# A change to a kernel

A Trainium2 kernel in raw Bass. Each change is traced through the code before it is run; then its result is given, and at the end why.

## The inputs

From the reference program:

~~~python
kernel_name = 'mk_seq_postln_d1_jaxref_r4_0c1eed'
~~~

The reference program's inputs, by name, type and shape:

~~~text
L0_attn_x: float32 [2, 2048, 256]
L0_attn_Wd: float32 [256, 256]
L0_attn_bd: float32 [256]
L0_attn_Wi: float32 [256, 256]
L0_attn_bi: float32 [256]
L0_attn_gamma: float32 [256]
L0_attn_beta: float32 [256]
L0_ffn_Wg: float32 [8, 256]
L0_ffn_routing_bias: float32 [8]
L0_ffn_W1: float32 [8, 682, 256]
L0_ffn_W2: float32 [8, 682, 256]
L0_ffn_W3: float32 [8, 256, 682]
L0_ffn_Ws1: float32 [682, 256]
L0_ffn_Ws2: float32 [682, 256]
L0_ffn_Ws3: float32 [256, 682]
~~~

## The kernel

This version passes the check below. Parts that the changes do not touch are left out, as marked.

~~~python
from contextlib import ExitStack
import numpy as np
import concourse.bass as bass
from concourse import mybir
P = 128
ALU = mybir.AluOpType
ACT = mybir.ActivationFunctionType
F32 = mybir.dt.float32
F16 = mybir.dt.float16
U32 = mybir.dt.uint32
AX_X = mybir.AxisListType.X
I32 = mybir.dt.int32
# ... lines 13 to 15 left out
TB = 256
JB = TB // P
XS = 16.0
WS = 64.0
def dims(H, D):
    full = H // P
    rem = H - full * P
    return full, rem, D // P
class Tally:
    def __init__(self, eng, sem, per_turn=0, turn=0):
        self.eng, self.sem, self.base, self.n = eng, sem, turn * per_turn, 0
    def add(self, ins):
        self.n += 1
        return ins.then_inc(self.sem, 1)
    def wait(self):
        self.eng.wait_ge(self.sem, self.base + self.n)
def build(nc, xT, x_tok, small, wpack, out):
    E1 = wpack.shape[0]
    E = E1 - 1
    K = 4
    N, D = x_tok.shape
    B = 2
    H = 682
    FC, REM, KD = dims(H, D)
    NC = FC + 1
    NT = N // P
    NSTEP = N // TT
    AHEAD = 2
    EARLY = NSTEP - AHEAD
    NS = N // TB
    S1 = 9
    S2 = NS - S1
    NR = K * N // TB + E
    MW = KD * (2 * FC + 1) * P
    DW = NC * D
    HVS = 4
    SLOTS = 3
    GS = 2
# ... lines 54 to 59 stand in the diff
    PAST = -3.0e38
    EARLY_TILES = NT - JT
    EARLY_CHOSEN = 8
    OG, OB, OR, OC, OGW = 0, D, 2 * D, 2 * D + E, 2 * D + E + 4
    OW = OGW + KD * E
    SM = OW + 2 * KD * D
    NG = K * N // P + E
    assert small.shape[1] == SM and KD == 2 and B == 2 and JB == 2 and NG * P < BIG
    assert HVS == 4 and NC == 6
    assert NT < FIELD and NR < FIELD and (NG + 1) * FIELD ** 2 < 1 << 24
    OWN = [[], [0, 1], [2], [3], [4], [], [5, 6]]
    EXTRA = [0, 2, 2, 3, 2, 0, 0]
    assert OWN[-1]
    assert len(EXTRA) == S2 and sum(EXTRA) == S1 and sorted(sum(OWN, [])) == list(range(S2))
    RW = D + E
    xs = nc.dram_tensor("rows_by_place", [NG * P, RW], F32, kind="Internal").ap()
    xs_values = xs[:, 0:D].bitcast(F16)
    ctx = ExitStack()
    with ctx:
        def sb(name, shape, dt):
            return ctx.enter_context(nc.sbuf_tensor(name, shape, dt))
        def sem(name):
            return ctx.enter_context(nc.semaphore(name))
# ... lines 83 to 88 left out
        y = y_sum[:, :, 0:D]
        y_rows = sb("y_rows", [P, NT, RW], F32)
        y_values = y_rows[:, :, 0:D].bitcast(F16)
        y_hl = y_values.rearrange("p n (s d) -> p n s d", s=2)
        y_weights = y_rows[:, :, D:RW]
        work = sb("work", [P, 13, KD * TT], F32)
        def kt(n):
            return work[:, n, :].rearrange("p (k t) -> p k t", k=KD)
        def jd(n):
            return work[:, n, :].rearrange("p (j d) -> p j d", j=JT)
        xt, dec, inj, st, u, zr = ([v(2 * n + b) for b in range(B)]
                                   for n, v in enumerate((kt, kt, kt, kt, jd, jd)))
        yT = kt(12)
        SETW = (MW + DW) // (KD * TT) + 1
        assert 2 * SETW <= 10
        neg_half = sb("neg_half", [P, JT], F32)
        start_state = sb("start_state", [P, 1], F32)
        half_beta = sb("half_beta", [P, D], F32)
        stat = sb("stat", [P, 8, 6], F32)
        mv1 = [sb(f"mv1{b}", [P, JT, 2], F32) for b in range(B)]
        mv2 = [sb(f"mv2{b}", [P, JT, 2], F32) for b in range(B)]
        ve = sb("ve", [P, JT], F32)
        rs1 = [sb(f"rs1{b}", [P, JT], F32) for b in range(B)]
        rs2 = [sb(f"rs2{b}", [P, JT], F32) for b in range(B)]
        nm2 = sb("nm2", [P, JT], F32)
        nb2 = [sb(f"nb2{b}", [P, JT], F32) for b in range(B)]
        gate_room = sb("gate_room", [P, NT, GW], F32)
        gate = gate_room[:, :, 0:E]
        chosen = sb("chosen", [P, NT, GW], F32)
        top = sb("top", [P, NT, 8], F32)
        best = sb("best", [P, NT, 8], F32)
        ex = sb("ex", [P, NT, E], F32)
# ... lines 121 to 136 left out
        stage = sb("stage", [P, MW + DW], F32)
        wshared = sb("wshared", [P, 2 * (MW + DW)], F16)
        def weight_set(flat):
            return (flat[:, 0:2 * MW].rearrange("p (s n) -> p s n", s=2),
                    flat[:, 2 * MW:2 * (MW + DW)].rearrange("p (s n) -> p s n", s=2))
        wa, w3 = zip(*[weight_set(f) for f in
                       [work[:, w * SETW:(w + 1) * SETW, :].rearrange("p n f -> p (n f)").bitcast(F16)
                        for w in range(2)] + [wshared]])
        SH = 2
        xb = ([sb(f"xb{n}", [P, 2 * KD, TB], F16) for n in range(2)]
              + [sb(f"xb_odd{n}", [P, 2 * KD, TB], F16) for n in range(2)]
              + [sb(f"xb_half{n}", [P, 2 * KD, P], F16) for n in range(2)])
        sil = sb("sil", [P, SLOTS, TB], F32)
        g32 = sb("g32", [P, SLOTS, TB], F32)
        g_hi = sb("g_hi", [P, NC, TB], F16)
        g_lo = sb("g_lo", [P, FC, TB], F16)
        eb = sb("eb", [P, JB, D], F32)
# ... lines 154 to 161 left out
        psA = ctx.enter_context(nc.psum_tensor("psA", [P, 4, 512], F32))
        psB = ctx.enter_context(nc.psum_tensor("psB", [P, 2, 512], F32))
        psC = ctx.enter_context(nc.psum_tensor("psC", [P, 2, 512], F32))
# ... lines 165 to 171 left out
        consts_ready = sem("consts_ready")
        pool_steps = sem("pool_steps")
        convert_steps = sem("convert_steps")
# ... lines 175 to 181 left out
        shared_low_ready = sem("shared_low_ready")
# ... lines 183 to 196 left out
        logits_ready = sem("logits_ready")
        shifted_ready = sem("shifted_ready")
        exps_ready = sem("exps_ready")
        early_steps = sem("early_steps")
        route_steps = sem("route_steps")
        mask_ready = sem("mask_ready")
        ranks_ready = sem("ranks_ready")
        blocks_ready = sem("blocks_ready")
        places_ready = sem("places_ready")
        pad_places_ready = sem("pad_places_ready")
        payload_ready = sem("payload_ready")
        scattered = [[sem(f"scattered{k}_{i}") for i in range(2)] for k in range(K)]
        pads_written = [sem(f"pads_written{e}") for e in range(E)]
# ... lines 210 to 222 stand in the diff
        rows_stored = sem("rows_stored")
        rows_gathered = [sem(f"rows_gathered{q}") for q in range(GS)]
        lot_ready = sem("lot_ready")
        norm_steps = sem("norm_steps")
        groups_normed = sem("groups_normed")
        out_stored = sem("out_stored")
        block = ctx.enter_context(nc.Block())
        gamma = sm[:, OG:OG + D]
        beta = sm[:, OB:OB + D]
        rb = sm[:, OR:OR + E]
        bd = sm[:, OC:OC + 2]
# ... lines 234 to 240 stand in the diff
        UP_PIECES = 4
        def parts_of(w, a, m):
            return [(wa[w][:, i, a:a + m] if a < MW else w3[w][:, i, a - MW:a - MW + m]) for i in range(2)]
        def whole(a, m):
            return m if a + m < MW + DW else m - D
        def tok(s):
            return (s % B) * (N // B) + s // B * TT
        def counted(eng, sem_, value):
            eng.wait_ge(sem_, value)
            eng.sem_inc(passed, 1)
        def one_row(ap, t):
            return ap[:, bass.ds(t, 1), :].rearrange("p a d -> p (a d)")
        def one(ap, t):
# ... lines 254 to 274 left out
        def expert_blocks(eng, w, row, run):
            full, half, first, group = row
            turns = eng.snap((full + 1) >> 1)
            def rows_from(n):
                return None if group is None else group + JB * n
            with eng.If(full > 0):
                with eng.Fori(0, turns) as i:
                    run(TB, first + 2 * i, rows_from(2 * i), 2 * w)
                    left = eng.snap(full - 2 * i)
                    with eng.If(left > 1):
                        run(TB, first + (2 * i + 1), rows_from(2 * i + 1), 2 * w + 1)
            with eng.If(half > 0):
                run(P, eng.snap(first + full), None if group is None else eng.snap(group + JB * full), 4 + w)
        def blocks_until(eng, e):
            full, half, first, _ = expert_row(eng, e)
            return eng.snap(eng.snap(first + full) + half)
# ... lines 291 to 296 left out
        def experts(eng, run, first=None):
            with eng.Fori(0, E // 2) as p:
                pair = pair_rows(eng, p)
                for w in range(2):
                    if first:
                        first(2 * p + w)
                    expert_blocks(eng, w, pair[w], lambda T, b, group, slot: run(w, T, b, group, slot))
        @block.sync
        def _(sp):
            sp.dma_start(sm[:, OW:SM], small[:, OW:SM]).then_inc(wdi_loaded, 16)
            spare = K * N
            def fill_spare():
                sp.wait_ge(consts_ready, NCONST)
# ... lines 310 to 320 left out
            def load_shared(b, i, slot):
# ... lines 322 to 325 left out
                sp.sem_inc(xb_loaded, 16)
# ... lines 327 to 330 left out
            def fill_residual(s):
                if s >= B:
                    sp.wait_ge(first_normed, s - B + 1)
                sp.dma_start(u[s % B], half_beta[:, :].unsqueeze(1).to_broadcast([P, JT, D]))\
# ... lines 335 to 358 left out
            def load_rows(T, b, group, slot):
                room_for(S1 + b)
                J = T // P
                for j in range(J):
                    r0 = nc.s_assert_within(sp.snap((group + j) * P), 0, (NG - 1) * P)
                    sp.dma_start_transpose(out=xb[slot][:, :, j * P:(j + 1) * P], in_=xs_values[bass.ds(r0, P), :])\
                        .then_inc(xb_loaded, 16)
                if J < JB:
                    sp.sem_inc(xb_loaded, 16)
                counted(sp, down_read, S1 + b)
                r0 = nc.s_assert_within(sp.snap(group * P), 0, (NG - J) * P)
                sp.dma_start(row_weights[slot][:, :, :],
                             xs[bass.ds(r0, T), D:RW].rearrange("(j p) e -> p j e", p=P)).then_inc(xb_loaded, 16)
# ... lines 372 to 381 left out
        def _(pool):
            pool.memset(ident[:, :], 0.0).then_inc(bases_written, 1)
            pool.memset(tri[:, :], 1.0).then_inc(bases_written, 1)
            pool.memset(seg[:, :, :], 1.0).then_inc(bases_written, 1)
            pool.wait_ge(bases_written, 3)
            pool.affine_select(out=ident[:, :], in_=ident[:, :], compare_op=ALU.not_equal, fill=1.0, base=0,
                               pattern=[[-1, P]], channel_multiplier=1).then_inc(consts_ready, 1)
            pool.affine_select(out=tri[:, :], in_=tri[:, :], compare_op=ALU.is_gt, fill=0.0, base=0,
                               pattern=[[1, P]], channel_multiplier=-1).then_inc(consts_ready, 1)
            pool.memset(seg[:, :, 0:1], 0.0).then_inc(consts_ready, 1)
            pool.memset(ones[:, :], 1.0).then_inc(consts_ready, 1)
            pool.memset(one8[:, :], 1.0).then_inc(consts_ready, 1)
            pool.memset(zeros[:, :], 0.0).then_inc(consts_ready, 1)
            pool.memset(neg_half[:, :], -0.5).then_inc(consts_ready, 1)
# ... lines 396 to 402 stand in the diff
                      allow_small_or_imprecise_dtypes=True).then_inc(consts_ready, 1)
            pool.sem_inc(down_read, 1)
            pool.sem_inc(gated_ready, HVS)
            pool.sem_inc(gated_low_ready, SLOTS)
            pool.sem_inc(rows_stored, 16)
            pool.wait_ge(small_loaded, 16)
            pool.wait_ge(consts_ready, NCONST)
            t = Tally(pool, pool_steps)
            def rstd1(s):
                b = s % B
                pool.wait_ge(moments1_ready, s + 1)
                t.add(pool.tensor_scalar(ve[:, :], mv1[b][:, :, 1], 4.0, 4.0 * LN_EPS, ALU.mult, ALU.add))
                t.wait()
                pool.tensor_tensor(rs1[b][:, :], ve[:, :], neg_half[:, :], ALU.pow).then_inc(rstd1_ready, 1)
            def rstd2(s):
# ... lines 418 to 422 left out
                t.add(pool.tensor_scalar(ve[:, :], mv2[b][:, :, 1], 1.0, LN_EPS / 4.0, ALU.mult, ALU.add))
                t.add(pool.tensor_scalar(nm2[:, :], mv2[b][:, :, 0], -1.0, 1.0, ALU.mult, ALU.mult))
                t.wait()
                t.add(pool.tensor_tensor(rs2[b][:, :], ve[:, :], neg_half[:, :], ALU.pow))
                t.wait()
                pool.tensor_tensor(nb2[b][:, :], nm2[:, :], rs2[b][:, :], ALU.mult).then_inc(rstd2_ready, 1)
            def add_x(s):
                b = s % B
                pool.wait_ge(u_filled[b], 16 * (s // B) + 16)
                pool.dma_start(u[b], x_tok[tok(s):tok(s) + TT, :].rearrange("(j p) d -> p j d", p=P),
                               accum_op=ALU.add).then_inc(x_loaded[b], 16)
            def fetch(n):
                pool.dma_start(stage[:, :], wpack[n]).then_inc(weights_loaded, 16)
            def high_part(t, w, a, m):
                t.add(pool.tensor_scalar(parts_of(w, a, m)[0], stage[:, a:a + m], WS, 1.0, ALU.mult, ALU.mult))
                t.add(pool.tensor_scalar(stage[:, a:a + m], stage[:, a:a + m], WS, 1.0, ALU.mult, ALU.mult))
# ... lines 439 to 449 stand in the diff
            add_x(1)
            for s in steps:
                rstd1(s)
                if B <= s + 1 < NSTEP:
# ... lines 454 to 460 stand in the diff
                if i == 0:
                    pool.wait_ge(weights_loaded, 16 * n + 16)
                if i % 2 == 0:
                    high_part(t, w, a, m)
                else:
                    t.wait()
                    low_part(t, w, a, m)
                if i == 2 * len(pieces) - 1:
# ... lines 469 to 475 stand in the diff
                    convert_step(t, n, w, i)
# ... lines 477 to 485 stand in the diff
            def pad_rows(e):
                pool.indirect_dma_start(
                    out=xs, out_offset=bass.IndirectOffsetOnAxis(ap=pad_at[:, e:e + 1], axis=0),
                    in_=zeros[:, :], in_offset=None, bounds_check=NG * P - 1, oob_is_err=False)\
                    .then_inc(pads_written[e], 16)
            def scatter(k, overlapped=0, beside=None):
                for n in range(NT):
                    if n > 1 and (n < overlapped or overlapped and n % 2 == 0):
                        pool.wait_ge(scattered[k][n % 2], 16 * (n // 2))
                    if n > 0 and (n >= overlapped and (n % 2 == 0 or not overlapped)):
                        pool.wait_ge(scattered[k][(n - 1) % 2], 16 * ((n - 1) // 2 + 1))
                    pool.indirect_dma_start(
                        out=xs, out_offset=bass.IndirectOffsetOnAxis(ap=place[:, k, n:n + 1], axis=0),
                        in_=y_rows[:, n, :], in_offset=None).then_inc(scattered[k][n % 2], 16)
                    if beside:
                        beside(n)
            def convert_beside(e, first, fetched):
                t = conversion(e + 1)
                def step(n):
                    if n == first and e >= 2:
                        counted(pool, down_ready, blocks_until(pool, e - 2) + S1)
                    if 0 <= n - first < 2 * len(pieces):
                        convert_step(t, e + 1, e % 2, n - first)
                    if n == fetched:
                        fetch(e + 2)
                return step
# ... lines 512 to 518 stand in the diff
            scatter(1, 0, convert_beside(1, 5, 20))
            pad_rows(1)
            pool.wait_ge(pads_written[1], 16)
            scatter(2)
            pad_rows(2)
            pool.wait_ge(pads_written[2], 16)
            scatter(3, 0, convert_beside(2, 1, 16))
            for e in range(3, E):
                pool.wait_ge(pads_written[e - 1], 16)
                pad_rows(e)
            turn = [0]
            def gather(k, n):
                m = turn[0]
# ... lines 532 to 556 left out
        def _(act):
            act.wait_ge(small_loaded, 16)
            def acts(s, ms=range(KD)):
# ... lines 560 to 562 left out
                for m in ms:
                    act.wait_ge(products_ready, 4 * s + 2 * m + 1)
                    act.activation(dec[b][:, m, :], psA[:, 2 * m, :], ACT.Sigmoid, bias=bd[:, m:m + 1])\
                        .then_inc(products_read, 1)
                    act.wait_ge(products_ready, 4 * s + 2 * m + 2)
                    act.activation(inj[b][:, m, :], psA[:, 2 * m + 1, :], ACT.Identity, bias=bi[:, m:m + 1])\
                        .then_inc(products_read, 1)
            def normed(s):
# ... lines 571 to 573 left out
                for j in range(JT):
                    last = act.activation(y[:, g0 + j, :], zr[b][:, j, :], ACT.Identity,
                                          scale=rs2[b][:, j:j + 1], bias=nb2[b][:, j:j + 1])
                last.then_inc(y_ready, 1)
                act.wait_ge(y_ready, s + 1)
                act.activation(y_hl[:, g0:g0 + JT, 0, :], y[:, g0:g0 + JT, :], ACT.Copy, scale=XS)\
                    .then_inc(y_high_ready, 1)
            def turned(s):
                act.wait_ge(yT_turned, s + 1)
                act.activation(yT, psC[:, :, :], ACT.Copy).then_inc(yT_ready, 1)
            def shared_high(i):
                a, m = pieces[i]
                if i == 0:
                    act.wait_ge(weights_loaded, 16)
                act.activation(parts_of(SH, a, m)[0], stage[:, a:a + m], ACT.Copy, scale=WS)\
# ... lines 589 to 591 left out
            for s in steps:
                if s:
                    normed(s - 1)
                if s + AHEAD < NSTEP:
                    acts(s + AHEAD, [0])
                if s:
                    turned(s - 1)
                if s + AHEAD < NSTEP:
                    acts(s + AHEAD, [1])
                if s < len(pieces):
                    shared_high(s)
            def last_rows():
                normed(NSTEP - 1)
                turned(NSTEP - 1)
            def ffn_block(g, T=TB, ahead=None, beside=None):
# ... lines 607 to 620 stand in the diff
                if ahead:
                    ahead()
                for c in range(first, NC):
                    if beside:
                        beside(c - 1)
                    if ahead:
                        high(c - first)
                        silu(c)
                    else:
                        silu(c)
                        high(c - first)
                for c in range(NC - first, NC):
                    high(c)
            def expert_rows(e, T, b, group, slot):
                ffn_block(b + S1, T)
# ... lines 636 to 638 left out
                J = T // P
                for j in range(J):
                    last = act.activation(eb[:, j, :], psB[:, j, 0:D], ACT.Copy,
                                          scale=row_weights[slot][:, j, e:e + 1])
                last.then_inc(down_read, 1)
                act.wait_ge(down_read, b + S1 + 2)
                r0 = nc.s_assert_within(act.snap(group * P), 0, (NG - J) * P)
                act.dma_start(xs[bass.ds(r0, T), 0:D].rearrange("(j p) d -> p j d", p=P), eb[:, 0:J, :])\
                    .then_inc(rows_stored, 16)
            def first_high(i):
                a, m = pieces[i]
# ... lines 650 to 652 left out
                act.activation(parts_of(0, a, m)[0], stage[:, a:a + m], ACT.Copy, scale=WS)\
# ... lines 654 to 663 left out
            for e in range(E):
                expert_blocks(act, e % 2, expert_row(act, e),
                              lambda T, b, group, slot: expert_rows(e, T, b, group, slot))
# ... lines 667 to 675 left out
            def store(lot):
                act.wait_ge(groups_normed, JB * sum(len(FINISH[i]) for i in LOTS[:lot + 1]))
                pairs = FINISH[LOTS[lot]]
                for run in [[q for q in pairs if q >= S1], [q for q in pairs if q < S1]]:
                    if run:
                        q, m = run[0], len(run)
                        act.dma_start(out[q * TB:(q + m) * TB, :].rearrange("(j p) d -> p j d", p=P),
# ... lines 683 to 694 left out
        def _(pe):
            pe.wait_ge(wdi_loaded, 16)
            def products(s, ms=range(KD)):
                b = s % B
                pe.wait_ge(xT_loaded[b], 16 * (s // B) + 16)
                for m in ms:
                    for w in range(2):
# ... lines 702 to 704 left out
                        for k in range(KD):
                            last = pe.matmul(psA[:, q, :], wdi[:, w, k, m * P:(m + 1) * P], xt[b][:, k, :],
                                             start=(k == 0), stop=(k == KD - 1))
                        last.then_inc(products_ready, 1)
            def states(s):
                b = s % B
                pe.wait_ge(states_ready, 2 * s + 2)
                for h in range(2):
                    if s:
                        pe.wait_ge(states_read, 2 * (s - 1) + h + 1)
                    for j in range(2):
                        for m in range(KD):
                            t0 = (2 * h + j) * P
                            last = pe.transpose(psB[:, h, j * D + m * P:j * D + (m + 1) * P],
                                                st[b][:, m, t0:t0 + P], ident[:, :])
                    last.then_inc(states_turned, 1)
            def y_turned(s):
# ... lines 722 to 725 left out
                for k in range(KD):
                    for j in range(JT):
                        last = pe.transpose(psC[:, k, j * P:(j + 1) * P], y[:, g0 + j, k * P:(k + 1) * P], ident[:, :])
                last.then_inc(yT_turned, 1)
            def gates(s):
                pe.wait_ge(yT_ready, s + 1)
                for j in range(JT):
                    for k in range(KD):
                        last = pe.matmul(psC[:, 0, j * E:(j + 1) * E], yT[:, k, j * P:(j + 1) * P],
                                         wg[:, k * E:(k + 1) * E], start=(k == 0), stop=(k == KD - 1))
                last.then_inc(logits_summed, 1)
# ... lines 737 to 741 left out
            def up(w, g, chunks, T=TB, slot=0):
                W = wa[w][:, :, :].rearrange("p s (k c n) -> p s k c n", k=KD, n=P)
                def side(dst, ci):
                    for k in range(KD):
                        for n, (ws, xs_) in enumerate([(0, 0), (0, 1), (1, 0)]):
                            last = pe.matmul(dst, W[:, ws, k, ci, :], xb[slot][:, KD * xs_ + k, 0:T],
                                             start=(k == 0 and n == 0), stop=(k == KD - 1 and n == 2))
                    return last
                pe.wait_ge(xb_loaded, 48 * g + 48)
                for c in chunks:
                    before = c - 4 if c >= 4 else (c + 4 if c + 4 < NC else c) - NC
                    pe.wait_ge(gated_ready, NC * g + before + 1 + HVS)
                    last = side(psA[:, c % HVS, 0:T], 2 * c)
                    if c < FC:
                        last = side(psA[:, c % HVS, TB:TB + T], 2 * c + 1)
                    last.then_inc(up_ready, 1)
            def down(w, g, T=TB):
                W3 = w3[w][:, :, :].rearrange("p s (c d) -> p s c d", d=D)
# ... lines 760 to 765 stand in the diff
                            for n, (a, ws) in enumerate([(g_hi, 0), (g_hi, 1), (g_lo, 0)]):
# ... lines 767 to 776 stand in the diff
                if between:
                    between()
                down(w, g, T)
            products(0)
            products(1, [0])
            pe.wait_ge(small_loaded, 16)
            pe.wait_ge(consts_ready, NCONST)
            states(0)
            products(1, [1])
            for s in steps:
                if s == EARLY:
                    pe.wait_ge(products_read, 4 * NSTEP)
                if s + AHEAD < NSTEP:
                    products(s + AHEAD, [0])
                if s:
                    y_turned(s - 1)
                if s + AHEAD < NSTEP:
                    products(s + AHEAD, [1])
                if s:
                    gates(s - 1)
                if s + 1 < NSTEP:
                    states(s + 1)
                if s == EARLY:
                    pe.wait_ge(shared_low_ready, UP_PIECES)
                    up(SH, 0, [0, 1], slot=early_slot(0))
                if s == EARLY + 1:
                    up(SH, 0, [2, 3], slot=early_slot(0))
            y_turned(NSTEP - 1)
# ... lines 805 to 818 stand in the diff
            r = blocks_until(pe, E - 1)
            for i in range(S1, NS):
                ffn_block(SH, r + i, slot=late_slot(i))
        @block.vector
        def _(dve):
            dve.wait_ge(small_loaded, 16)
            dve.wait_ge(consts_ready, NCONST)
            t = Tally(dve, dve_steps)
            def scan(s, m):
                b = s % B
                dve.wait_ge(products_read, 4 * s + 2 * m + 2)
                if m == 0 and s >= B:
                    dve.wait_ge(states_turned, 2 * (s - B) + 2)
                before = st[b][:, m, TT - 1:TT] if s >= B else start_state[:, :]
                if s >= B:
                    dve.wait_ge(states_ready, 2 * (s - B) + m + 1)
                dve.tensor_tensor_scan(st[b][:, m, :], dec[b][:, m, :], inj[b][:, m, :], before,
                                       ALU.mult, ALU.add).then_inc(states_ready, 1)
            def first_norm(s):
                b = s % B
                for j in range(JT):
                    if j % 2 == 0:
                        dve.wait_ge(states_turned, 2 * s + j // 2 + 1)
                    ins = dve.bn_stats(stat[:, j, :], psB[:, j // 2, (j % 2) * D:(j % 2 + 1) * D])
# ... lines 843 to 850 left out
                for j in range(JT):
                    ins = dve.scalar_tensor_tensor(zr[b][:, j, :], psB[:, j // 2, (j % 2) * D:(j % 2 + 1) * D],
                                                   mv1[b][:, j, 0:1], gamma, ALU.subtract, ALU.mult)
# ... lines 854 to 862 left out
                for j in range(JT):
                    ins = dve.scalar_tensor_tensor(zr[b][:, j, :], zr[b][:, j, :], rs1[b][:, j:j + 1], u[b][:, j, :],
                                                   ALU.mult, ALU.add)
# ... lines 866 to 870 left out
                    ins = dve.bn_stats(stat[:, JT + j, :], zr[b][:, j, :])
                t.add(ins)
                t.wait()
                for j in range(JT):
                    ins = dve.bn_aggr(mv2[b][:, j, :], stat[:, JT + j, :])
                ins.then_inc(moments2_ready, 1)
            def low_rows(s):
                g0 = tok(s) // P
                dve.wait_ge(y_high_ready, s + 1)
                dve.scalar_tensor_tensor(y_hl[:, g0:g0 + JT, 1, :], y[:, g0:g0 + JT, :], XS,
                                         y_hl[:, g0:g0 + JT, 0, :], ALU.mult, ALU.subtract).then_inc(y_low_ready, 1)
            def shared_low(i):
                a, m = pieces[i]
# ... lines 884 to 894 stand in the diff
                dve.tensor_tensor(gate[:, g0:g0 + JT, :], psC[:, 0, 0:JT * E].rearrange("p (t e) -> p t e", e=E),
                                  rb.unsqueeze(1).to_broadcast([P, JT, E]), ALU.add).then_inc(logits_ready, 1)
            ngroup, nfull, nblock, upto, b_upto, start, limit, tail = (cnt[:, n, :] for n in range(8))
            flat = "p e t -> p (e t)"
            def largest(lo, hi):
                for n in range(lo, hi):
                    ins = dve.max(top[:, n, :], gate[:, n, :])
                t.add(ins)
                t.wait()
                t.add(dve.tensor_copy(best[:, lo:hi, 0:K], top[:, lo:hi, 0:K]))
                t.wait()
            def choose(lo, hi):
                for n in range(lo, hi):
# ... lines 908 to 920 left out
            def shift():
                dve.tensor_tensor(ex[:, :, :], gate[:, :, :], top[:, :, 0:1].to_broadcast([P, NT, E]), ALU.subtract)\
                    .then_inc(shifted_ready, 1)
            def weigh():
                dve.wait_ge(exps_ready, 1)
                t.add(dve.tensor_tensor(ex[:, :, :], ex[:, :, :], mask_h[:, :, :], ALU.mult))
# ... lines 927 to 931 left out
                dve.scalar_tensor_tensor(y_weights, ex[:, :, :], 1.0 / WS,
                                         es[:, :].unsqueeze(2).to_broadcast([P, NT, E]), ALU.mult, ALU.mult)\
                    .then_inc(payload_ready, 1)
            def count():
# ... lines 936 to 939 left out
                t.add(dve.tensor_tensor_scan(inc[:, :, :].rearrange(flat), seg[:, :, :].rearrange(flat),
                                             tot[:, :, :].rearrange(flat), 0.0, ALU.mult, ALU.add))
                t.wait()
                t.add(dve.tensor_scalar(cnt_i[:, 0, :], inc[:, :, NT - 1], 1.0, P - 1.0, ALU.mult, ALU.add))
# ... lines 944 to 949 left out
                t.add(dve.tensor_tensor_scan(upto, one8[:, :], ngroup, 0.0, ALU.mult, ALU.add))
                t.wait()
                t.add(dve.tensor_tensor(start, upto, ngroup, ALU.subtract))
                t.add(dve.tensor_tensor(inc[:, :, :], tot[:, :, :], inc[:, :, :], ALU.subtract))
                t.wait()
            def sizes():
# ... lines 956 to 961 left out
                t.add(dve.tensor_tensor(nblock, ngroup, nfull, ALU.subtract))
                t.wait()
                t.add(dve.tensor_tensor_scan(b_upto, one8[:, :], nblock, 0.0, ALU.mult, ALU.add))
                t.wait()
                t.add(dve.tensor_tensor(b_upto, b_upto, nblock, ALU.subtract))
                t.wait()
                both = ngroup.rearrange("p (q w) -> p q w", w=2)
                t.add(dve.scalar_tensor_tensor(pair_n[:, :], both[:, :, 1], float(FIELD), both[:, :, 0],
                                               ALU.mult, ALU.add))
                t.add(dve.scalar_tensor_tensor(nblock, start, float(FIELD), b_upto, ALU.mult, ALU.add))
                t.wait()
                t.add(dve.scalar_tensor_tensor(pairs[:, :], pair_n[:, :], float(FIELD),
                                               b_upto.rearrange("p (q w) -> p q w", w=2)[:, :, 0],
                                               ALU.mult, ALU.add))
                t.wait()
                dve.scalar_tensor_tensor(blocks[:, :], nblock, float(FIELD), ngroup, ALU.mult, ALU.add)\
                    .then_inc(blocks_ready, 1)
            def places():
                t.add(dve.scalar_tensor_tensor(inc[:, :, :], start.unsqueeze(2).to_broadcast([P, E, NT]), -float(P),
                                               inc[:, :, :], ALU.mult, ALU.add))
                t.wait()
                t.add(dve.tensor_tensor(key[:, :, :], inc[:, :, :].rearrange("p e t -> p t e"),
                                        psC[:, 1, 0:NT * E].rearrange("p (t e) -> p t e", e=E), ALU.subtract))
                t.wait()
                t.add(dve.scalar_tensor_tensor(key[:, :, :], key[:, :, :], BIG, mask_h[:, :, :], ALU.add, ALU.mult))
# ... lines 987 to 991 left out
                dve.tensor_scalar(place[:, :, :], top[:, :, 0:K].rearrange("p t k -> p k t"), -1.0, BIG,
                                  ALU.mult, ALU.add).then_inc(places_ready, 1)
            def pads():
                t.add(dve.scalar_tensor_tensor(tail, start, float(P), cnt_i[:, 0, :], ALU.mult, ALU.add))
                t.add(dve.tensor_scalar(limit, upto, float(P), None, ALU.mult))
                t.wait()
                t.add(dve.tensor_tensor(pad[:, :], tail, iota_r[:, :].to_broadcast([P, E]), ALU.add))
                t.wait()
                t.add(dve.tensor_scalar(pad[:, :], pad[:, :], 1.0 - P, None, ALU.add))
                t.wait()
                t.add(dve.tensor_tensor(pad2[:, :], pad[:, :], limit, ALU.is_ge))
                t.wait()
                dve.scalar_tensor_tensor(pad_at[:, :], pad2[:, :], BIG, pad[:, :], ALU.mult, ALU.add)\
                    .then_inc(pad_places_ready, 1)
            def first_low(i):
                a, m = pieces[i]
# ... lines 1008 to 1036 stand in the diff
                        beside()
                    if c in (3, 5) and later is not None:
                        first_low(later + (c == 5))
                    if c:
                        low(c - 1)
                low(NC - 1)
            def add_shared(g, i):
                dve.wait_ge(down_ready, g + 1)
                for j in range(JB):
                    n = i * JB + j
                    ins = dve.scalar_tensor_tensor(one(y, n), psB[:, j, 0:D], 1.0 / WS, one(y, n), ALU.mult, ALU.add)
                ins.then_inc(down_read, 1)
            t = Tally(dve, dve_steps)
            for s, m in ((0, 0), (0, 1), (1, 0)):
                scan(s, m)
            for s in steps:
# ... lines 1053 to 1057 left out
                if 1 <= s <= len(pieces):
                    shared_low(s - 1)
            logits(NSTEP - 2)
            early = Tally(dve, early_steps)
            late = Tally(dve, route_steps)
# ... lines 1063 to 1087 left out
            experts(dve, lambda w, T, b, group, slot: ffn_block(b + S1, T))
            r = blocks_until(dve, E - 1)
            t = Tally(dve, norm_steps)
            def finish(lot, pairs):
# ... lines 1092 to 1108 left out
                t.add(dve.tensor_scalar(r_.bitcast(I32), a.bitcast(I32), -1.0, float(0x5f3759df), ALU.mult, ALU.add))
                for _ in range(3):
                    t.wait()
                    t.add(dve.tensor_tensor(a, r_, r_, ALU.mult))
                    t.wait()
                    t.add(dve.scalar_tensor_tensor(a, a, -0.5, v, ALU.mult, ALU.mult))
                    t.wait()
                    t.add(dve.scalar_tensor_tensor(r_, a, 1.5, r_, ALU.add, ALU.mult))
                t.wait()
                dve.scalar_tensor_tensor(nb[:, 0:m], mean, -1.0, r_, ALU.mult, ALU.mult).then_inc(lot_ready, 1)
# ... lines 1119 to 1133 left out
def pack(a):
    x = np.asarray(a["L0_attn_x"])
    B, T, D = x.shape
    x_tok = np.ascontiguousarray(x.reshape(B * T, D))
    xT = np.ascontiguousarray(x_tok.T.reshape(D // P, P, B * T).transpose(1, 0, 2))
    def cols(v):
        return np.asarray(v).reshape(D // P, P).T
    def rows(m):
        m = np.asarray(m)
        return m.reshape(D // P, P, -1).transpose(1, 0, 2).reshape(P, -1)
    small = np.concatenate(
        [np.broadcast_to(np.asarray(a[f"L0_attn_{n}"])[None], (P, D)) for n in ("gamma", "beta")]
        + [np.broadcast_to(np.asarray(a["L0_ffn_routing_bias"])[None], (P, a["L0_ffn_routing_bias"].shape[0]))]
        + [cols(a["L0_attn_bd"]), cols(a["L0_attn_bi"]), rows(np.asarray(a["L0_ffn_Wg"]).T)]
        + [rows(a["L0_attn_Wd"]), rows(a["L0_attn_Wi"])], axis=1)
    W1 = np.concatenate([np.asarray(a["L0_ffn_Ws1"])[None], np.asarray(a["L0_ffn_W1"])])
    W2 = np.concatenate([np.asarray(a["L0_ffn_Ws2"])[None], np.asarray(a["L0_ffn_W2"])])
    W3 = np.concatenate([np.asarray(a["L0_ffn_Ws3"])[None], np.asarray(a["L0_ffn_W3"])])
    E1, H, _ = W1.shape
    FC, REM, KD = dims(H, D)
    up = np.zeros((E1, P, KD, 2 * FC + 1, P), W1.dtype)
# ... lines 1155 to 1166 stand in the diff
    import concourse.bacc as bacc
    from concourse.bass_utils import run_bass_kernel_spmd
    arrays = pack(inputs)
    nc = bacc.Bacc("TRN2", target_bir_lowering=False, num_devices=1)
    args = [nc.dram_tensor(n, v.shape, mybir.dt.from_np(v.dtype), kind="ExternalInput").ap()
            for n, v in arrays.items()]
    out = nc.dram_tensor("out", arrays["x_tok"].shape, F32, kind="ExternalOutput").ap()
    build(nc, *args, out)
    r = run_bass_kernel_spmd(nc, [arrays], core_ids=[0])
    return r.results[0]["out"].reshape(inputs["L0_attn_x"].shape)
~~~

## The check

Each version is built for the chip and then run in the instruction-level simulator with its race detector on. The run must end, and the outputs must be finite and agree with the reference within bounds. A version can fail by a data race, a semaphore race, a deadlock, NaN or inf, wrong values, a read of memory that it has not written, or a refusal by the build. The simulator fills memory that was never written with NaN and refuses most reads of bytes that still belong to an earlier tile.

## Change 1, to the kernel above

~~~diff
--- before.py
+++ after.py
@@ -54,6 +54,9 @@
     FIELD_BITS = 7
     FIELD = 1 << FIELD_BITS
     R2 = 64
+    Q = 32
+    QV = REM - Q
+    MIXED = [(0, Q + 2 * QV), (R2, R2 + Q)]
     BIG = 32768.0
     GW = E + K
     CHOSEN = 3.0e38
@@ -210,13 +213,14 @@
         weight_set_ready = sem("weight_set_ready")
         first_high_ready = sem("first_high_ready")
         first_low_ready = sem("first_low_ready")
-        sets_cleared = sem("sets_cleared")
+        sets_free = sem("sets_free")
         xb_loaded = sem("xb_loaded")
         spare_filled = sem("spare_filled")
         up_ready = sem("up_ready")
         silu_ready = sem("silu_ready")
         gated_ready = sem("gated_ready")
         gated_high_ready = sem("gated_high_ready")
+        high_doubled = sem("high_doubled")
         gated_low_ready = sem("gated_low_ready")
         down_ready = sem("down_ready")
         down_read = sem("down_read")
@@ -234,7 +238,7 @@
         bi = sm[:, OC + 2:OC + 4]
         wg = sm[:, OGW:OGW + KD * E]
         wdi = sm[:, OW:OW + 2 * KD * D].rearrange("p (w k e) -> p w k e", w=2, k=KD)
-        NCONST = 14
+        NCONST = 13
         steps = range(NSTEP)
         MP = MW // 4
         pieces = [(a * MP, MP) for a in range(4)] + [(MW, DW // 2), (MW + DW // 2, DW // 2)]
@@ -396,7 +400,6 @@
             pool.memset(start_state[:, :], 0.0).then_inc(consts_ready, 1)
             pool.memset(y_sum[:, :, D:RW], 0.0).then_inc(consts_ready, 1)
             pool.memset(g_hi[:, :, :], 0.0).then_inc(consts_ready, 1)
-            pool.memset(w3[SH][:, 1, FC * D:DW], 0.0).then_inc(consts_ready, 1)
             pool.memset(gate_room[:, :, E:GW], PAST).then_inc(consts_ready, 1)
             pool.memset(best[:, :, K:8], PAST).then_inc(consts_ready, 1)
             pool.iota(iota_r[:, :], pattern=[[P, 1]], base=0, channel_multiplier=1,
@@ -439,11 +442,11 @@
             def low_part(t, w, a, m):
                 hi, lo = parts_of(w, a, m)
                 full = whole(a, m)
-                t.add(pool.tensor_tensor(lo[:, 0:full], stage[:, a:a + full], hi[:, 0:full], ALU.subtract))
+                t.add(pool.tensor_tensor(lo, stage[:, a:a + m], hi, ALU.subtract))
                 if full < m:
                     t.wait()
-                    t.add(pool.tensor_tensor(lo[0:R2, full:m], stage[0:R2, a + full:a + m], hi[0:R2, full:m],
-                                             ALU.subtract))
+                    for r, end in MIXED:
+                        t.add(pool.tensor_scalar(lo[r:end, full:m], hi[r:end, full:m], 1.0, 1.0, ALU.mult, ALU.mult))
             fetch(0)
             pool.tensor_scalar(half_beta[:, :], beta, 0.5, 1.0, ALU.mult, ALU.mult).then_inc(half_beta_ready, 1)
             add_x(0)
@@ -454,7 +457,7 @@
                     add_x(s + 1)
                 rstd2(s)
                 if s == len(pieces):
-                    pool.wait_ge(shared_low_ready, len(pieces) + 1)
+                    pool.wait_ge(shared_low_ready, len(pieces) + len(MIXED))
                     fetch(1)
             def convert_step(t, n, w, i):
                 a, m = pieces[i // 2]
@@ -469,7 +472,7 @@
                     t.wait()
                     pool.sem_inc(weight_set_ready, 1)
             def conversion(n):
-                return Tally(pool, convert_steps, 3 * len(pieces) + 1, n - 2)
+                return Tally(pool, convert_steps, 3 * len(pieces) + len(MIXED), n - 2)
             def convert(n, w):
                 t = conversion(n)
                 for i in range(2 * len(pieces)):
@@ -477,9 +480,7 @@
             pool.wait_ge(products_ready, 4 * NSTEP)
             pool.wait_ge(states_turned, 2 * NSTEP)
             pool.wait_ge(first_normed, NSTEP)
-            for w in range(2):
-                pool.memset(w3[w][:, 1, FC * D:DW], 0.0).then_inc(sets_cleared, 1)
-            pool.wait_ge(sets_cleared, 2)
+            pool.sem_inc(sets_free, 1)
             pool.wait_ge(places_ready, 1)
             pool.wait_ge(payload_ready, 1)
             pool.wait_ge(spare_filled, 16)
@@ -512,7 +513,7 @@
             scatter(0, 20)
             pool.wait_ge(pad_places_ready, 1)
             pad_rows(0)
-            pool.wait_ge(first_low_ready, len(pieces) + 1)
+            pool.wait_ge(first_low_ready, len(pieces) + len(MIXED))
             fetch(2)
             pool.wait_ge(blocks_ready, 1)
             pool.wait_ge(pads_written[0], 16)
@@ -607,14 +608,17 @@
                 def silu(c):
                     act.wait_ge(up_ready, NC * g + c + 1)
                     act.wait_ge(gated_ready, NC * g + c + 1 - SLOTS + HVS)
-                    n = P if c < FC else REM
+                    n = P if c < FC else R2
                     r0 = 0 if c < FC else R2
                     act.activation(sil[r0:r0 + n, c % SLOTS, 0:T], psA[0:n, c % HVS, 0:T], ACT.Silu,
                                    scale=1.0 / (XS * WS)).then_inc(silu_ready, 1)
                 def high(c):
                     act.wait_ge(gated_ready, NC * g + c + 1 + HVS)
-                    n = P if c < FC else REM
+                    n = P if c < FC else R2
                     act.activation(g_hi[0:n, c, 0:T], g32[0:n, c % SLOTS, 0:T], ACT.Copy).then_inc(gated_high_ready, 1)
+                    if c == FC:
+                        act.activation(g_hi[R2 + Q:P, c, 0:T], g32[0:Q, c % SLOTS, 0:T], ACT.Copy)\
+                            .then_inc(high_doubled, 1)
                 first = SLOTS if ahead else 1
                 for c in range(first):
                     silu(c)
@@ -760,6 +764,8 @@
                 pe.wait_ge(down_read, g + 1)
                 for c in range(NC):
                     pe.wait_ge(gated_low_ready, NC * g + c + 1 + SLOTS)
+                    if c == FC:
+                        pe.wait_ge(high_doubled, g + 1)
                     for j in range(T // P):
                         o = psB[:, j, 0:D]
                         if c < FC:
@@ -767,10 +773,7 @@
                                 pe.matmul(o, a[:, c, j * P:(j + 1) * P], W3[:, ws, c, :],
                                           start=(c == 0 and n == 0), stop=False)
                         else:
-                            r = R2 + REM
-                            for ws in range(2):
-                                last = pe.matmul(o, g_hi[0:r, c, j * P:(j + 1) * P], W3[0:r, ws, c, :],
-                                                 start=False, stop=(ws == 1))
+                            last = pe.matmul(o, g_hi[:, c, j * P:(j + 1) * P], W3[:, 1, c, :], start=False, stop=True)
                 last.then_inc(down_ready, 1)
             def ffn_block(w, g, T=TB, slot=0, between=None):
                 up(w, g, range(NC), T, slot)
@@ -805,14 +808,14 @@
             up(SH, 0, [4, 5], slot=early_slot(0))
             gates(NSTEP - 1)
             pe.wait_ge(states_read, 2 * NSTEP)
-            pe.wait_ge(shared_low_ready, len(pieces) + 1)
+            pe.wait_ge(shared_low_ready, len(pieces) + len(MIXED))
             down(SH, 0)
             pe.wait_ge(logits_ready, NSTEP)
             ffn_block(SH, 1, slot=early_slot(1), between=ranks)
             for g in range(2, S1):
                 ffn_block(SH, g, slot=early_slot(g))
             pe.wait_ge(blocks_ready, 1)
-            pe.wait_ge(first_low_ready, len(pieces) + 1)
+            pe.wait_ge(first_low_ready, len(pieces) + len(MIXED))
             pe.sem_inc(weight_set_ready, 1)
             experts(pe, lambda w, T, b, group, slot: ffn_block(w, b + S1, T, slot),
                     first=lambda e: counted(pe, weight_set_ready, e + 1))
@@ -884,11 +887,12 @@
                 hi, lo = parts_of(SH, a, m)
                 dve.wait_ge(shared_high_ready, i + 1)
                 full = whole(a, m)
-                dve.scalar_tensor_tensor(lo[:, 0:full], stage[:, a:a + full], WS, hi[:, 0:full],
-                                         ALU.mult, ALU.subtract).then_inc(shared_low_ready, 1)
+                dve.scalar_tensor_tensor(lo, stage[:, a:a + m], WS, hi, ALU.mult, ALU.subtract)\
+                    .then_inc(shared_low_ready, 1)
                 if full < m:
-                    dve.scalar_tensor_tensor(lo[0:R2, full:m], stage[0:R2, a + full:a + m], WS, hi[0:R2, full:m],
-                                             ALU.mult, ALU.subtract).then_inc(shared_low_ready, 1)
+                    dve.wait_ge(shared_low_ready, i + 1)
+                    for r, end in MIXED:
+                        dve.tensor_copy(lo[r:end, full:m], hi[r:end, full:m]).then_inc(shared_low_ready, 1)
             def logits(s):
                 g0 = tok(s) // P
                 dve.wait_ge(logits_summed, s + 1)
@@ -1008,29 +1012,31 @@
                 hi, lo = parts_of(0, a, m)
                 dve.wait_ge(first_high_ready, i + 1)
                 if i == 0:
-                    dve.wait_ge(sets_cleared, 2)
+                    dve.wait_ge(sets_free, 1)
                 full = whole(a, m)
-                dve.scalar_tensor_tensor(lo[:, 0:full], stage[:, a:a + full], WS, hi[:, 0:full],
-                                         ALU.mult, ALU.subtract).then_inc(first_low_ready, 1)
+                dve.scalar_tensor_tensor(lo, stage[:, a:a + m], WS, hi, ALU.mult, ALU.subtract)\
+                    .then_inc(first_low_ready, 1)
                 if full < m:
-                    dve.scalar_tensor_tensor(lo[0:R2, full:m], stage[0:R2, a + full:a + m], WS, hi[0:R2, full:m],
-                                             ALU.mult, ALU.subtract).then_inc(first_low_ready, 1)
+                    dve.wait_ge(first_low_ready, i + 1)
+                    for r, end in MIXED:
+                        dve.tensor_copy(lo[r:end, full:m], hi[r:end, full:m]).then_inc(first_low_ready, 1)
             def ffn_block(g, T=TB, beside=None, later=None):
                 def gated(c):
                     dve.wait_ge(gated_low_ready, NC * g + c + 1)
                     dve.wait_ge(silu_ready, NC * g + c + 1)
-                    r0, n = (0, P) if c < FC else (R2, REM)
-                    src = psA[:, c % HVS, TB:TB + T] if c < FC else psA[R2:R2 + REM, c % HVS, 0:T]
+                    r0, n = (0, P) if c < FC else (R2, R2)
+                    src = psA[:, c % HVS, TB:TB + T] if c < FC else psA[R2:P, c % HVS, 0:T]
                     dve.scalar_tensor_tensor(g32[0:n, c % SLOTS, 0:T], src, 1.0 / (XS * WS),
                                              sil[r0:r0 + n, c % SLOTS, 0:T], ALU.mult, ALU.mult).then_inc(gated_ready, 1)
                 def low(c):
                     dve.wait_ge(gated_high_ready, NC * g + c + 1)
                     if c < FC:
-                        dst, n = g_lo[:, c, 0:T], P
+                        rows = [(g_lo[:, c, 0:T], 0, P)]
                     else:
-                        dst, n = g_hi[R2:R2 + REM, c, 0:T], REM
-                    dve.tensor_tensor(dst, g32[0:n, c % SLOTS, 0:T], g_hi[0:n, c, 0:T], ALU.subtract)\
-                        .then_inc(gated_low_ready, 1)
+                        rows = [(g_hi[R2:R2 + Q, c, 0:T], 0, Q), (g_hi[Q:REM, c, 0:T], Q, REM)]
+                    for dst, r, end in rows:
+                        last = dve.tensor_tensor(dst, g32[r:end, c % SLOTS, 0:T], g_hi[r:end, c, 0:T], ALU.subtract)
+                    last.then_inc(gated_low_ready, 1)
                 for c in range(NC):
                     gated(c)
                     if c == 1 and beside:
@@ -1155,12 +1161,16 @@
     for n, w in enumerate((W1, W2)):
         wt = w.transpose(0, 2, 1).reshape(E1, KD, P, H).transpose(0, 2, 1, 3)
         up[:, :, :, n:2 * FC:2, :] = wt[..., :FC * P].reshape(E1, P, KD, FC, P)
-        up[:, :, :, 2 * FC, n * 64:n * 64 + REM] = wt[..., FC * P:]
+        up[:, :, :, 2 * FC, n * 64:n * 64 + 32] = wt[..., FC * P:FC * P + 32]
+        for r in range(32, 32 + 3 * (REM - 32), REM - 32):
+            up[:, :, :, 2 * FC, n * 64 + r:n * 64 + r + REM - 32] = wt[..., FC * P + 32:]
     down = np.zeros((E1, P, FC + 1, D), W3.dtype)
     w3t = W3.transpose(0, 2, 1)
     down[:, :, :FC] = w3t[:, :FC * P].reshape(E1, FC, P, D).transpose(0, 2, 1, 3)
-    for n in range(2):
-        down[:, n * 64:n * 64 + REM, FC] = w3t[:, FC * P:]
+    for r in (0, 64, 96):
+        down[:, r:r + 32, FC] = w3t[:, FC * P:FC * P + 32]
+    for r in range(32, 32 + 3 * (REM - 32), REM - 32):
+        down[:, r:r + REM - 32, FC] = w3t[:, FC * P + 32:]
     wpack = np.concatenate([up.reshape(E1, P, -1), down.reshape(E1, P, -1)], axis=2)
     return {"xT": xT, "x_tok": x_tok, "small": np.ascontiguousarray(small), "wpack": np.ascontiguousarray(wpack)}
 def kernel(**inputs):
~~~

### Trace

1. Hunks in order.
   - Constants: `Q = 32`, `QV = REM - Q`, `MIXED`. With H = 682, FC = 5 and REM = 42, so QV = 10 and MIXED = [(0, 52), (64, 96)].
   - Semaphores: `sets_cleared` becomes `sets_free`; `high_doubled` is new.
   - `NCONST` goes from 14 to 13 and the shared `w3[SH]` memset goes.
   - Pool `low_part`: full-width subtract, then two copies of hi into lo. Wait counts go from `len(pieces) + 1` to `+ len(MIXED)`, and `conversion` follows.
   - Pool: the two `w3[w]` memsets become `pool.sem_inc(sets_free, 1)`.
   - ACT: `silu` and `high` use 64 rows for chunk 5; a second copy goes to `g_hi[96:128]`.
   - PE `down`: an extra wait, and one 128-row matmul for chunk 5 in place of two.
   - DVE: `shared_low`, `first_low`, `gated`, `low`.
   - `pack`: row layout of the remainder in `up` and `down`.

2. Constants count. The printed increments of `consts_ready` are ident, tri, seg, ones, one8, zeros, neg_half (7), start_state, y_sum, g_hi (10), gate_room, best, iota (13). This equals `NCONST = 13`.

3. Packing. `range(32, 62, 10)` gives 32, 42, 52. Call the first 32 remainder rows A and the last 10 rows v. Each 64-column half of `up` holds A at 0:32, v at 32:42, 42:52 and 52:62, and zeros at 62:64. `down` chunk 5 holds A at 0:32, 64:96 and 96:128, v at 32, 42 and 52, and zeros at 62:64. Both slice widths are 10, so the assignments fit.

4. Values on the activation side. `silu(5)` reads `psA[0:64]` and writes `sil[64:128]`. `gated(5)` reads `psA[64:128]` and `sil[64:128]` and writes `g32[0:64]`. `high(5)` writes `g_hi[0:64]`, then `g_hi[R2 + Q:P]`, that is 96:128, from `g32[0:32]`. `low(5)` writes 64:96 as A's low part and 32:42 as v's low part.
   - Final rows: 0:32 A hi, 32:42 v lo, 42:62 v hi twice, 62:64 zero, 64:96 A lo, 96:128 A hi.
   - On the weight side MIXED replaces rows 0:52 and 64:96 of the low half by hi. Rows 52:62 and 96:128 keep low.
   - Products: A hi·hi, v lo·hi, v hi·hi, v hi·lo, A lo·hi, A hi·lo. Each of the three terms occurs once for A and once for v, and rows 62:64 give 0·0. The sum is what the two old matmuls formed.

5. Does the in-place `low` destroy something still needed? The second instruction reads and writes `g_hi[32:42]` at equal addresses, element for element. Hi for v survives at 42:62, from other copies in `g32`. Both instructions wait on `gated_high_ready`, which follows the 0:64 copy. Nothing is lost.

6. Are the operands legal? New starts are 0, 32, 64 and 96. The operand at 32 has 10 rows, those at 64 have 32 or 64, and the one at 96 has 32, so none runs past partition 127. In `low` the inputs are `g32[0:32]` with `g_hi[0:32]`, then `g32[32:42]` with `g_hi[32:42]`: each pair starts in one quadrant. The Trainium skill's vector-engine page ties the hang to two SBUF inputs in different quadrants, so its condition is not met. The weight copies have one tensor input each. Pool works on SBUF only, with fp16 in and out, and multiplying by 1.0 is exact.

7. `g_hi[96:128]` read by PE before it is written? Chunk 5 in `down` waits for `gated_low_ready` and then `pe.wait_ge(high_doubled, g + 1)`. ACT increments `high_doubled` once per block. Block 0 gives 1 and the wait is 1; block 8 gives 9; an expert block b has g = b + 9; the last shared blocks use r + i, which continues the same sequence. ACT alone increments it, and the copy carrying it waits for nothing that PE's `down` of that block must supply. Closed against both a stale read and a cycle.

8. Can the doubling copy overwrite rows that PE still reads for block g − 1? `high(5)` of block g follows `gated(5)`, which follows `silu(5)` and `up_ready` of block g. PE issues `up` of g after `down` of g − 1. The Trainium skill's TensorE page says matmuls start and end in program order, so that `up_ready` implies the old reads ended. Block 0, whose `up` runs early, has no predecessor.

9. Can DVE overwrite `g32` slot 2 (5 % 3) while the doubling copy reads it? The next writer is `gated(2)` of block g + 1. `gated_low_ready` reaches its value through `low(5)`, which needs only the first copy, so that wait alone does not cover the second. But `gated(2)` also waits for `silu_ready >= NC * (g + 1) + 3`, incremented by `silu(2)`, which ACT issues after the doubling copy. The Trainium skill calls the ScalarE queue strict FIFO, and the datapath finishes the earlier copy first. For blocks with `ahead`, `ahead()` runs after `silu(0)` to `silu(2)` of that block and `high(5)` is still the block's last. This closes through `silu_ready`.

10. ACT writing 96:128 while DVE runs `low(5)`: DVE touches `g_hi` rows 0:42 and 64:96. Partitions are disjoint; `g32` is only read by both.

11. Next block's `high(5)` rewriting 0:64: it waits for `gated(5)` of that block, which DVE issues after `low(5)` of the former. Closed.

12. Low weights, Pool. The last piece is (MW + 768, 768), so full = 512 and `full:m` is chunk 5. The subtract writes all of lo, `t.wait()` follows, then two disjoint copies. Per set the tally is 6·2 + 6 + 2 = 20; `conversion` gives 3·6 + 2 = 20 per turn. The final `t.wait()` precedes `weight_set_ready`.

13. Low weights, DVE. At i = 5, six increments have been made; the self-wait is `i + 1` = 6, so the subtract has ended before the copies overwrite it. The two copies bring the count to 8 = `len(pieces) + len(MIXED)`, which the Pool fetches and PE now wait for. The same holds for `first_low_ready`. PE's earlier wait for `UP_PIECES` = 4 is unaffected. The copies read hi, for which `shared_high_ready` or `first_high_ready` was awaited.

14. Removed memsets. Does any PE read of lo rest on the zeros? Every row of lo is now written by the full-width subtract, from `stage` rows the DMA fills. Nothing reads an unwritten byte.

15. `sets_free`. It is raised after Pool's waits on `products_ready`, `states_turned` and `first_normed`. A sequencer increment may pass earlier engine work, but what must be finished is the readers named in those waits, not a Pool instruction; the memset it formerly proved is gone. DVE waits for 1 and then writes set 0; its own scans are finished by then too, since Pool waited on `states_turned` and `first_normed`. Pool's own writes to set 1 come after the same waits. ACT's `first_high` guard is left out and unchanged, so no claim is made on it.

16. PSUM accumulation in `down`: chunk 0's first matmul has `start`, and the one matmul of chunk 5 has `stop=True` for each j. `last` is defined for T = 128 and 256. Reads of `psA` remain in the quadrants used before: 0 and 1 for ACT, 2 and 3 for DVE after `silu_ready`.

17. Weighing: no fault found in layout, counts or ordering. The riskiest access is the second ACT read of `g32`, not covered by `gated_low_ready`; `dve.wait_ge(silu_ready, NC * g + c + 1)` closes it. The forecast is that the version passes, with small doubt left for the parts left out.

Verdict before the run: it passes the check (chance of passing: 88 in 100).

### Result

The version failed with a data race.

~~~text
RaceCondition: Serialization hazard (Pool instruction with Q7 core 4 reading SBUF partitions 64-79 then Pool instruction with Q7 core 0 reading SBUF partitions 64-79): the earlier instruction completes at semaphore $148 >= 144 and engine Pool has only waited for $148 >= 128 when the current instruction issues; two Q7 cores both reading, or both writing, the same 16 SBUF partitions at the same time can corrupt data and hang the Pool engine (seen on trn2 hardware). Make the Pool engine wait for the earlier instruction's completion before it issues the current one.
Earlier instruction:
I-2240 :  PL DMACopy out=[dt.float32@rows_by_place_set:[[264, 17408], [1, 264]]] in=[dt.float32@y_rows_set+4224:[[8448, 128], [1, 264]], dt.uint32@place_set+48:[[128, 128], [1, 1]], R[Pool_last_index_2238]] queue=qPoolDynamic mode=Copy oob_is_err=True cce_op=AluOpType.bypass single_packet=False ant_dge_precooked=False  update:S[scattered1_0]+=16
Current instruction:
I-2245 :  PL TensorScalarPtr out=[dt.float16@work_set+1722624:[[26624, 32], [1, 256]]] in=[dt.float16@work_set+1721088:[[26624, 32], [1, 256]], 1, 1] op0=AluOpType.mult reverse0=False op1=AluOpType.mult reverse1=False apply_transpose=False is_tensor_scalar_addr=False is_scalar_tensor_tensor=False is_tensor_tensor_scan=False negate_second_output=False  update:S[convert_steps]++1
~~~

## Trying a fix

The message pairs I-2240, the indirect scatter reading place_set+48 (k = 1, n = 16), with I-2245, the 32-row fp16 copy from hi into lo. In convert_beside(1, 5, 20), n = 16 is conversion step 11, the last low_part. Its operand starts at partition 64 through MIXED, so core 0 serves partitions 64-79, which core 4 serves for the scatter. The scatter completes at 16 * 9 = 144; Pool has waited for 128. scatter(3) repeats this at n = 12, and later conversions likely meet other indirect transfers. The repair needs Pool to keep each core on its own partitions. Nested operations starting at partition 0 do this everywhere, whereas a wait in one scatter would leave the others. The DVE copies have no Q7 cores and stay.

~~~diff
--- before.py
+++ after.py
@@ -446,6 +446,11 @@
                 if full < m:
                     t.wait()
-                    for r, end in MIXED:
-                        t.add(pool.tensor_scalar(lo[r:end, full:m], hi[r:end, full:m], 1.0, 1.0, ALU.mult, ALU.mult))
+                    t.add(pool.tensor_scalar(lo[0:R2 + Q, full:m], hi[0:R2 + Q, full:m], 1.0, 1.0, ALU.mult, ALU.mult))
+                    t.wait()
+                    t.add(pool.tensor_tensor(lo[0:R2, full:m], stage[0:R2, a + full:a + m], hi[0:R2, full:m],
+                                             ALU.subtract))
+                    t.wait()
+                    t.add(pool.tensor_scalar(lo[0:Q + 2 * QV, full:m], hi[0:Q + 2 * QV, full:m], 1.0, 1.0,
+                                             ALU.mult, ALU.mult))
             fetch(0)
             pool.tensor_scalar(half_beta[:, :], beta, 0.5, 1.0, ALU.mult, ALU.mult).then_inc(half_beta_ready, 1)
@@ -473,5 +478,5 @@
                     pool.sem_inc(weight_set_ready, 1)
             def conversion(n):
-                return Tally(pool, convert_steps, 3 * len(pieces) + len(MIXED), n - 2)
+                return Tally(pool, convert_steps, 3 * len(pieces) + len(MIXED) + 1, n - 2)
             def convert(n, w):
                 t = conversion(n)
~~~

Every Pool operand of the remainder now starts at partition 0, so core 4 alone serves 64-79. The nested writes leave hi in 0:52 and 64:96 and low in 52:64 and 96:128, as before. Each overwrite follows t.wait(). Three operations replace two, so the tally per set is 12 + 6 + 3 = 21, matching conversion. The remaining risk is a second fault, hidden by the first, in the expert blocks or a left-out line; it looks small. Chance of passing: 87 in 100.

The patched version passed the check.

The run confirms that starting the remainder's Pool operands at partition 0 cures the fault; the patched version was not run on a chip. The change keeps its single 128-row matmul and gives up one more Pool operation per conversion, with rows 0:64 subtracted twice. The same `low_part` serves `scatter(3, 0, convert_beside(2, 1, 16))`, so that place needs no further edit. The indirect transfers beside later conversions were a guess at left-out lines. The try's sentence that the repair "needs" Pool to keep each core on its own partitions is too strong: by the message, a wait for the scatter before the copy at each such place would also do.

## Why change 1 failed

The deciding rule comes from the message: Pool must wait for an earlier instruction before it issues one in which a different Q7 core reads the same 16 SBUF partitions that the earlier one reads, or writes the same 16 that the earlier one writes. Cores count from the operand's start partition. Before the change the remainder used `lo[0:R2, full:m]`, start 0, so each core kept its own partitions with no wait. A chip is at risk too: the message reports corruption and hangs on trn2.

The trace in hindsight. The miss begins in step 6. It listed the starts "0, 32, 64 and 96", then closed the Pool copies with "Pool works on SBUF only", checking legality but not which core serves a start of 64. Step 12 then looked only at "two disjoint copies" and the semaphore tally. It did not place `low_part` beside the scatter that `convert_beside` runs it under, although `beside(n)` follows `indirect_dma_start(...)` with no wait on that n, and `t.wait()` covers only `convert_steps`.

The conclusion of step 9 also holds by another route: PE issues `up` of block g + 1 only after `pe.wait_ge(high_doubled, g + 1)` in `down` of block g, so `silu_ready` of block g + 1 comes after the doubling copy has completed.

Step 17 repeats the miss: it reports no fault in ordering and names the second ACT read of `g32` as the riskiest access, while the unordered access was a Pool copy. The counts in steps 2, 12 and 13 recount correctly for the failing version; in the patched version the tally of step 12 is 21 in place of 20.

To carry over. When a change moves the start partition of a Pool compute instruction's operand, or takes away a wait between two Pool instructions, work out which Q7 core serves each 16 partitions. Compare it with every Pool instruction that may still be in flight, indirect DMAs included, reads with reads and writes with writes.
